# A change to a kernel

A Trainium2 kernel in raw Bass. Each change is traced through the code before it is run; then its result is given, and at the end why.

## The inputs

From the reference program:

~~~python
kernel_name = 'mk_seq_preln_d2_jaxref_r8_9b059a'
~~~

The reference program's inputs, by name, type and shape:

~~~text
L0_attn_x: bfloat16 [1, 2048, 256]
L0_attn_W_qkv: bfloat16 [256, 768]
L0_attn_b_qkv: bfloat16 [768]
L0_attn_W_out: bfloat16 [256, 256]
L0_attn_b_out: bfloat16 [256]
L0_ffn_router_w: float32 [2048, 256]
L0_ffn_router_b: float32 [2048]
L0_ffn_expert_w: float32 [8, 256, 256]
L0_ffn_expert_b: float32 [8, 256]
L1_attn_d_kv_w: float32 [64, 256]
L1_attn_d_kv_b: float32 [64]
L1_attn_u_k_w: float32 [2048, 64]
L1_attn_u_k_b: float32 [2048]
L1_attn_u_v_w: float32 [2048, 64]
L1_attn_u_v_b: float32 [2048]
L1_attn_d_q_w: float32 [64, 256]
L1_attn_d_q_b: float32 [64]
L1_attn_u_q_w: float32 [2048, 64]
L1_attn_u_q_b: float32 [2048]
L1_attn_qr_w: float32 [1024, 64]
L1_attn_qr_b: float32 [1024]
L1_attn_out_w: float32 [256, 2048]
L1_attn_out_b: float32 [256]
L1_ffn_SU_ug: float32 [256]
L1_ffn_SU_dp: float32 [1024]
L1_ffn_Wscale_ug: float32 [2048]
L1_ffn_Wscale_dp: float32 [256]
L1_ffn_W_up: float32 [1024, 256]
L1_ffn_W_gate: float32 [1024, 256]
L1_ffn_W_down: float32 [256, 1024]
~~~

## The kernel

This version passes the check below. Parts that the changes do not touch are left out, as marked.

~~~python
from contextlib import ExitStack
import concourse.bass as bass
import numpy as np
from concourse import mybir
F32 = mybir.dt.float32
BF16 = mybir.dt.bfloat16
F16 = mybir.dt.float16
F32R = mybir.dt.float32r
ACT = mybir.ActivationFunctionType
ALU = mybir.AluOpType
AX_X = mybir.AxisListType.X
P = 128
BANK = 512
EPS = 1e-5
MASKED = -1e30
class Chain:
    def __init__(self, sem):
        self.sem, self.n = sem, 0
    def next(self):
        self.n += 1
        return self.n
# ... lines 22 to 28 left out
def decoder_two_layers(nc, x_in, wq0, bq0, wk0, bk0, wv, bv, wout, bout, rwT, ewT, eb3, c_pick,
                       dlatT, blat, uq, uk, bq, uv, buv, qr1T, qr2T, br1, br2, outwT, outb,
                       su_ug, su_dp, ws_ug, ws_dp, wupT, wgateT, wdownT,
                       c_ident, c_mask, c_blocks, c_had, c_trig, out):
    T, D = x_in.shape[1], x_in.shape[2]
    NT, KD, NB = T // P, D // P, T // BANK
    NH, HD = 16, 16
    E, O = 8, D
    EO = E * O
    C, DH = 64, 128
    INTER = wupT.shape[1]
# ... lines 40 to 47 stand in the diff
        single = [ctx.enter_context(nc.psum_tensor(f"{n}{use}", [P, w * BANK], F32))
                  for n, w in (("psS", 4), ("psT", 1), ("psU", 1), ("psO", 1), ("psP", 1))]
        return single[0], single[1:3], single[3], single[4], [t[:, :].bitcast(BF16) for t in single[1:3]]
    eight = ExitStack()
    psS, psT, psO, psP, psTb = eight_banks(eight, 0)
    dve_step = Chain(sem("dve_step"))
    pool_step = Chain(sem("pool_step"))
    ident = sb(top, "ident", [P, P])
    identb = sb(top, "identb", [P, P], BF16)
    x2 = sb(top, "x2", [P, NT, D])
    rden = sb(top, "rden", [P, 2])
    def norm_tiles(ctx, tag):
        return (sb(ctx, f"stats{tag}", [P, NT, 6]), sb(ctx, f"mv{tag}", [P, NT, 2]), sb(ctx, f"rstd{tag}", [P, NT]))
    def norm_vector(tiles, x, h, var_ready, root_ready, rows_ready):
        stats, mv, rstd = tiles
        for t in range(NT):
            ins = dve.bn_stats(stats[:, t, :], x[:, t, :])
        ins.then_inc(dve_step.sem, 1)
        dve.wait_ge(dve_step.sem, dve_step.next())
        for t in range(NT):
            ins = dve.bn_aggr(mv[:, t, :], stats[:, t, :])
        ins.then_inc(dve_step.sem, 1)
        dve.wait_ge(dve_step.sem, dve_step.next())
        dve.tensor_scalar(rstd[:, :], mv[:, :, 1], EPS, None, ALU.add).then_inc(var_ready, 1)
        dve.wait_ge(root_ready, 1)
        dve.reciprocal(rstd[:, :], rstd[:, :]).then_inc(dve_step.sem, 1)
        dve.wait_ge(dve_step.sem, dve_step.next())
        for t in range(NT):
            dve.tensor_scalar(h[:, t, :], x[:, t, :], mv[:, t, 0:1], rstd[:, t:t + 1],
                              ALU.subtract, ALU.mult).then_inc(rows_ready, 1)
    def norm_scalar(tiles, var_ready, root_ready):
        rstd = tiles[2]
        act.wait_ge(var_ready, 1)
        act.activation(rstd[:, :], rstd[:, :], ACT.Sqrt).then_inc(root_ready, 1)
# ... lines 82 to 84 left out
    def turn_tensor(h, idn, dt, rows_ready, turned, by_vector, by_scalar):
        per = 4 if dt == F32 else 8
        groups = turn_jobs(per)
        for g, group in enumerate(groups):
            bank = psT[g % 2][:, :] if dt == F32 else psTb[g % 2]
            if g >= 2:
                pe.wait_ge((by_vector, by_scalar)[g % 2], g // 2)
            for n, (t, k) in enumerate(group):
                pe.wait_ge(rows_ready, t + 1)
                ins = pe.transpose(bank[:, n * P:(n + 1) * P], h[:, t, k * P:(k + 1) * P], idn)
            ins.then_inc(turned, 1)
        pe.wait_ge(by_vector, len(groups) // 2)
        pe.wait_ge(by_scalar, len(groups) // 2)
    def turn_vector(hT, dt, turned, by_vector):
        per = 4 if dt == F32 else 8
        for g, group in enumerate(turn_jobs(per)):
            bank = psT[g % 2][:, :] if dt == F32 else psTb[g % 2]
            t, k = group[0]
            if g % 2 == 0:
                dve.wait_ge(turned, g + 1)
                dve.tensor_copy(hT[:, k, t * P:(t + per) * P], bank[:, 0:per * P]).then_inc(by_vector, 1)
    def turn_scalar(hT, dt, turned, by_scalar):
        per = 4 if dt == F32 else 8
        for g, group in enumerate(turn_jobs(per)):
            bank = psT[g % 2][:, :] if dt == F32 else psTb[g % 2]
            t, k = group[0]
            if g % 2 == 1:
                act.wait_ge(turned, g + 1)
                act.copy(hT[:, k, t * P:(t + per) * P], bank[:, 0:per * P]).then_inc(by_scalar, 1)
    first_layer = ExitStack()
# ... lines 115 to 119 left out
    def first_attention():
        L = ExitStack()
        norm = norm_tiles(L, 0)
# ... lines 123 to 128 left out
        bq_b, bk_b = (sb(L, f"{n}_b", [P, PAIRS + 1], BF16) for n in ("bq", "bk"))
        bq_f, bk_f = (sb(L, f"{n}_f", [P, PAIRS + 1]) for n in ("bq", "bk"))
# ... lines 131 to 145 left out
        N = ExitStack()
# ... lines 147 to 157 left out
        var_ready, root_ready, rows_ready = sem("a_var"), sem("a_root"), sem("a_rows")
        turned, by_vector, by_scalar = sem("a_turned"), sem("a_byv"), sem("a_bys")
# ... lines 160 to 457 left out
        def gpsimd():
            pool.wait_ge(v_taken, NT)
            for (kind, *at), n in walked(order):
# ... lines 461 to 474 left out
                elif kind == "round":
                    part, = at
                    if part == 2:
                        continue
                    rows = slice(0, 96) if part == 0 else slice(64, 96)
# ... lines 480 to 492 left out
                elif kind == "shift":
# ... lines 494 to 496 left out
                    for h, rows in enumerate((slice(32, 64), slice(96, P))):
                        pool.tensor_tensor(qB[rows, h, c * BANK:(c + 1) * BANK].rearrange("p (r q) -> p r q", r=4),
                                           nmT[rows, c % 2:c % 2 + 1, :].broadcast_to([32, 4, P]), blocks[rows, :, :],
                                           ALU.mult).then_inc(shifted, 1)
                        pool.wait_ge(shifted, 2 * n["shift"] + h + 1)
        def sync():
            sp.dma_start(ident[:, :], c_ident).then_inc(loaded, 16)
            sp.dma_start(x1[:, :, :], x_in[0].rearrange("(t p) d -> p t d", p=P)).then_inc(loaded, 16)
            sp.dma_start(maskf[:, :], c_mask).then_inc(loaded, 16)
            sp.dma_start(rf[:, :, :], rwT.rearrange("(k p) n -> p k n", p=P)).then_inc(loaded_moe, 16)
            sp.dma_start(ef[:, :, :], ewT.rearrange("(k p) n -> p k n", p=P)).then_inc(loaded_moe, 16)
            sp.dma_start(bf[:, :], eb3).then_inc(loaded_moe, 16)
            sp.dma_start(pick[:, :, :], c_pick).then_inc(loaded_moe, 16)
# ... lines 510 to 512 left out
        tensor()
        gpsimd()
# ... lines 515 to 520 stand in the diff
        hB = sb(L, "hB", [P, NT, D], BF16)
        hBT = sb(L, "hBT", [P, KD, T], BF16)
# ... lines 523 to 532 left out
        var_ready, root_ready, rows_ready = sem("m_var"), sem("m_root"), sem("m_rows")
        turned, by_vector, by_scalar = sem("m_turned"), sem("m_byv"), sem("m_bys")
# ... lines 535 to 544 left out
        def tensor():
            turn_tensor(hB, identb[:, :], BF16, rows_ready, turned, by_vector, by_scalar)
            def logits(t):
                if t:
                    pe.wait_ge(logit_taken, 4 * t)
                for j in range(4):
                    cols = slice(j * BANK, (j + 1) * BANK)
# ... lines 552 to 625 left out
        def scalar():
# ... lines 627 to 647 left out
            def scale_experts(t):
# ... lines 649 to 651 left out
                for e in range(E // 2, E):
                    bank = (psO, psP)[e // 2 - 2]
                    act.wait_ge(expert_ready, 4 * t + e // 2 + 1)
                    act.activation(scaled[:, e - E // 2, :], bank[:, (e % 2) * O:(e % 2 + 1) * O], ACT.Copy,
                                   scale=csum[:, t % 2, e:e + 1]).then_inc(scaled_ready, 1)
# ... lines 657 to 666 left out
        def gpsimd():
            def over(t):
# ... lines 669 to 673 left out
                for m in range(2):
                    if t or m:
                        pool.wait_ge(above, 2 * t + m)
                    pool.tensor_tensor(sel[:, b, :, m, :], Lg[:, b, :, :],
                                       two[:, b, m:m + 1, :].broadcast_to([P, E, O]), ALU.subtract).then_inc(above, 1)
            def add_scaled(t):
                pool.wait_ge(mixed, t + 1)
                pool.wait_ge(above, 2 * min(t + 2, NT))
                for e in range(E // 2):
# ... lines 683 to 685 left out
                    pool.tensor_tensor(x2[:, t, :], x2[:, t, :], scaled[:, e, :], ALU.add).then_inc(added, 1)
# ... lines 687 to 692 left out
        scalar()
        tensor()
# ... lines 695 to 902 stand in the diff
        prob = sb(L, "prob", [P, 2, HB])
        parts = sb(L, "parts", [P, RING, 2, HB], F16)
        partsT = sb(L, "partsT", [P, RING, 2, HB // P, P], F16)
        beta_h = sb(L, "beta_h", [P, 1])
        both_sums = sb(L, "both_sums", [P, 2, 2, C])
        ctxp = sb(L, "ctxp", [P, NT, 2, 2 * C], F16)
        ctxT = sb(L, "ctxT", [P, 2, 2 * BATCH, P], F16)
        part = sb(L, "part", [P, D])
# ... lines 911 to 918 left out
        landed = [sem(f"b_landed{s}") for s in range(RING)]
# ... lines 920 to 943 left out
        def tensor():
# ... lines 945 to 961 left out
            def scores(n, g):
# ... lines 963 to 973 left out
                for m in range(2):
                    bank = psS[:, (2 * n + g) % 3, m * BANK:(m + 1) * BANK]
# ... lines 976 to 980 left out
            def context(n, g):
# ... lines 982 to 987 left out
                if g == 0 and outputs(n + 2 - LATER):
                    pe.wait_ge(out_taken, outputs(n + 2 - LATER))
# ... lines 990 to 995 left out
            def output(n):
                if not has_output(n):
                    return
                b, place = batch(n), n % BATCH
                pe.wait_ge(ctx_landed[b % 2], 16 * (b // 2 + 1))
                if n + LATER - 2 >= TILES:
                    pe.wait_ge(ctx_taken, TILES)
                if outputs(n):
# ... lines 1004 to 1010 stand in the diff
            for piece in range(12):
                project(0, piece)
            scores(0, 0)
            scores(0, 1)
            for n in range(TILES + LATER):
# ... lines 1016 to 1018 left out
                context(n - 2, 1)
                output(n - LATER)
# ... lines 1021 to 1032 stand in the diff
                cols = slice(j * BANK, (j + 1) * BANK)
                dve.wait_ge(piece_ready, 12 * head + piece + 1)
                if 4 * head + j:
                    dve.wait_ge(added_up, 4 * head + j)
                dve.scalar_tensor_tensor(out=rot[kind][:, :], in0=psP[:, :], scalar=br[kind][:, head:head + 1],
                                         in1=trig[:, kind, cols], op0=ALU.add, op1=ALU.mult).then_inc(rotated, 1)
            def rest(head, piece):
                slot = q_slot(head, piece // 3)
                dve.wait_ge(folded, 4 * head + piece // 3 + 1)
                dve.scalar_tensor_tensor(out=q_lo[latent, slot, :], in0=psP[latent, :], scalar=beta_h[latent, 0:1],
                                         in1=q_hi[latent, slot, :].bitcast(F32), op0=ALU.add,
                                         op1=ALU.subtract).then_inc(rested, 1)
# ... lines 1045 to 1153 left out
        def gpsimd():
# ... lines 1155 to 1182 left out
            def rest_keys(head, j):
                pool.wait_ge(round_done, 4 * head + j + 1)
                pool.tensor_tensor(k_lo[head % 2][rotary, j * BANK:(j + 1) * BANK], whole[latent, :],
                                   rounded[latent, :].bitcast(F32), ALU.subtract).then_inc(rests_done, 1)
                pool.wait_ge(rests_done, 8 * head + 2 * j + 2)
            def split(n):
                if not 0 <= n < TILES:
                    return
                head, i = divmod(n, NT)
                mean = both_sums[:, n % 2, 0, :]
                mine = slice(head % 2 * C, (head % 2 + 1) * C)
                pool.wait_ge(ctx_taken, n + 1)
                if head >= 2:
                    b = batch(n) - NT // BATCH
                    pool.wait_ge(ctx_landed[b % 2], 16 * (b // 2 + 1))
                pool.tensor_tensor(mean, mean, both_sums[:, n % 2, 1, :], ALU.add).then_inc(ctx_split, 1)
                pool.wait_ge(ctx_split, 3 * n + 1)
                pool.tensor_copy(ctxp[:, i, 0, mine], mean).then_inc(ctx_split, 1)
# ... lines 1201 to 1206 stand in the diff
                pool.wait_ge(out_taken, outputs(n) + 1)
                pool.tensor_tensor(x2[:, n % NT, :], x2[:, n % NT, :], part[:, :], ALU.add).then_inc(out_added, 1)
# ... lines 1209 to 1211 left out
            for j in range(NB):
# ... lines 1213 to 1216 left out
            for n in range(TILES + LATER + 1):
                head, i = n // NT + 1, n % NT
                j, turn = divmod(i - 2, 3)
# ... lines 1220 to 1225 stand in the diff
                if n < TILES:
                    pool.wait_ge(low_done, 2 * n + 1)
                if ahead and 2 <= i <= 13 and turn == 0:
                    add_up(head, j)
                if ahead and 2 <= i <= 13 and turn == 1:
                    rest_queries(head, j, 2 * (n + 1))
                if ahead and 2 <= i <= 13 and turn == 2:
                    rest_keys(head, j)
                split(n - 3)
        def sync():
            def turn_probabilities(n, g):
                s = half_at(n, g)
                sp.wait_ge(low_done, 2 * n + g + 1)
                if turns(n, g) > 1:
                    sp.wait_ge(pv_done, 2 * n + g + 1 - RING)
# ... lines 1241 to 1249 left out
            def turn_contexts(n):
# ... lines 1251 to 1256 left out
                sp.dma_start_transpose(ctxT[:, b % 2, :, :],
                                       ctxp[:, i:i + BATCH, :, :].rearrange("p t a c -> p (t a c)")).then_inc(ctx_landed[b % 2], 16)
# ... lines 1259 to 1273 left out
        nc.all_engine_barrier()
        banks.close()
# ... lines 1276 to 1281 stand in the diff
        hD = sb(L, "hD", [P, NT, D])
        hDT = [sb(L, f"hDT{q}", [P, KD, T], F32R) for q in range(2)]
# ... lines 1284 to 1296 left out
        var_ready, root_ready, rows_ready = sem("f_var"), sem("f_root"), sem("f_rows")
        scales_ready = sem("f_scales")
        up_ready, up_high, up_low = sem("f_up_ready"), sem("f_up_high"), sem("f_up_low")
        butterflied, turned, h_high, h_low = sem("f_butterfly"), sem("f_turned"), sem("f_h_high"), sem("f_h_low")
# ... lines 1301 to 1308 left out
        def sync():
            sp.dma_start(had[:, :, :], c_had.rearrange("s p n -> p s n")).then_inc(loaded, 16)
            for u, w in enumerate((wupT, wgateT)):
                sp.dma_start(wug[:, u, :, :], w.rearrange("(k p) n -> p k n", p=P)).then_inc(loaded, 16)
            sp.dma_start(wdn[:, :, :], wdownT.rearrange("(k p) n -> p k n", p=P)).then_inc(loaded, 16)
            sp.dma_start(su1[:, :], su_ug).then_inc(loaded, 16)
            sp.dma_start(su2[:, :], su_dp).then_inc(loaded, 16)
            sp.dma_start(wsc[:, :, :], ws_ug).then_inc(loaded, 16)
            sp.dma_start(wsd[:, :], ws_dp.partition_broadcast(P)).then_inc(loaded, 16)
            for t in range(NT):
                sp.wait_ge(out_added, t + 1)
                sp.dma_start(out[0, t * P:(t + 1) * P, :], ot[:, t % 2, :]).then_inc(stored[t % 2], 16)
            sp.wait_ge(stored[0], 16 * (NT // 2))
            sp.wait_ge(stored[1], 16 * (NT // 2))
# ... lines 1323 to 1414 left out
        def scalar():
# ... lines 1416 to 1430 left out
            for c in range(NB):
                for m in range(NI):
# ... lines 1433 to 1436 left out
                    act.activation(sg[:, b, :], psS[:, (2 * b + 1) * BANK:(2 * b + 2) * BANK], ACT.Silu,
                                   scale=wsc[:, 1, m:m + 1]).then_inc(silu_done, 1)
        def gpsimd():
            pool.wait_ge(loaded, LOADS)
            src, dst, done = wdn, wdnH, 0
            for h in halvings:
                a, o = (w[:, :, :].rearrange("p (b two h) n -> p b two (h n)", two=2, h=h) for w in (src, dst))
                for side, op in enumerate((ALU.add, ALU.subtract)):
                    if done:
                        pool.wait_ge(butterflied, done)
                    pool.tensor_tensor(o[:, :, side, :], a[:, :, 0, :], a[:, :, 1, :], op).then_inc(butterflied, 1)
                    done += 1
                src, dst = dst, src
        sync()
        vector()
        scalar()
# ... lines 1453 to 1462 stand in the diff
def kernel(**inputs):
    import numpy as np
# ... lines 1465 to 1467 left out
    T, D = a["L0_attn_x"].shape[1:]
    NH, HD, C, DH, E = 16, 16, 64, 128, 8
# ... lines 1470 to 1473 left out
    for name, w, b1 in (("q", W[:, 0:D], b[0:D]), ("k", W[:, D:2 * D], b[D:2 * D])):
        cols = np.zeros((D, NH // 2, 2, 64), w.dtype)
        cols[..., 0:HD] = w.reshape(D, NH // 2, 2, HD)
        rows = np.zeros((NH // 2, 2, 64), w.dtype)
# ... lines 1478 to 1486 left out
    both = np.zeros((3, 32, E * D), np.float32)
# ... lines 1488 to 1535 left out
~~~

## The check

Each version is built for the chip and then run in the instruction-level simulator with its race detector on. The run must end, and the outputs must be finite and agree with the reference within bounds. A version can fail by a data race, a semaphore race, a deadlock, NaN or inf, wrong values, a read of memory that it has not written, or a refusal by the build. The simulator fills memory that was never written with NaN and refuses most reads of bytes that still belong to an earlier tile. The race detector takes semaphore waits and drains, with what follows from them, as order. Queue order serves between TensorE's matmuls and transposes, except in the row-tile case below; on another engine it does not order a compute instruction's write after an earlier compute instruction's read, whatever the distance. It also counts as data races, when nothing orders them, two engines on one PSUM bank and 32-partition quadrant, reads included; two matmuls from different row tiles of one tiling mode into one bank and quadrant; and two Pool instructions in which different Q7 cores both read or both write the same 16 partitions, the cores being counted from each operand's start partition. A wait on an engine's compute instruction covers its earlier compute instructions. Most reads of SBUF or PSUM bytes last written under another tensor's name are refused, padding included.

## Change 1, to the kernel above

~~~diff
--- before.py
+++ after.py
@@ -40,8 +40,8 @@
     NI = INTER // P
     pe, dve, act, pool, sp = nc.tensor, nc.vector, nc.scalar, nc.gpsimd, nc.sync
     top = ExitStack()
-    def sb(ctx, name, shape, dt=F32):
-        return ctx.enter_context(nc.sbuf_tensor(name, shape, dt))
+    def sb(ctx, name, shape, dt=F32, side=None):
+        return ctx.enter_context(nc.sbuf_tensor(name, shape, dt, side=side))
     def sem(name):
         return top.enter_context(nc.semaphore(name))
     def eight_banks(ctx, use):
@@ -515,6 +515,41 @@
         nc.all_engine_barrier()
         M.close()
         L.close()
+    first_attention()
+    early = ExitStack()
+    trig = sb(early, "trig", [P, 2, T], side="right")
+    raw = ExitStack()
+    outw_s = sb(raw, "outw_s", [P, NH, D], side="right")
+    uv_s = sb(raw, "uv_s", [P, NH, C], side="right")
+    buv_s = sb(raw, "buv_s", [P, NH], side="right")
+    outb_s = sb(raw, "outb_s", [P, D], side="right")
+    blat_s = sb(raw, "blat_s", [P, 1], side="right")
+    dlat_s = sb(raw, "dlat_s", [P, KD, P], side="right")
+    uq_s = sb(raw, "uq_s", [P, NH, C], side="right")
+    uk_s = sb(raw, "uk_s", [P, NH, C], side="right")
+    bq_s = sb(raw, "bq_s", [P, NH], side="right")
+    qr_s = [sb(raw, f"qr_s{r}", [P, NH, C], side="right") for r in range(2)]
+    br_s = [sb(raw, f"br_s{r}", [P, NH], side="right") for r in range(2)]
+    second_loaded = sem("l_loaded")
+    SECOND_LOADS = 19 * 16
+    latent, rotary = slice(C, 2 * C), slice(0, C)
+    def load_second_weights():
+        sp.dma_start(outw_s[:, :, :], outwT.rearrange("(h p) n -> p h n", p=P)).then_inc(second_loaded, 16)
+        sp.dma_start(uv_s[:, :, :], uv.rearrange("(h p) n -> p h n", p=P)).then_inc(second_loaded, 16)
+        sp.dma_start(uq_s[:, :, :], uq.rearrange("(h p) n -> p h n", p=P)).then_inc(second_loaded, 16)
+        sp.dma_start(uk_s[:, :, :], uk.rearrange("(h p) n -> p h n", p=P)).then_inc(second_loaded, 16)
+        sp.dma_start(dlat_s[:, :, :], dlatT.rearrange("(k p) n -> p k n", p=P)).then_inc(second_loaded, 16)
+        sp.dma_start(blat_s[:, :], blat).then_inc(second_loaded, 16)
+        sp.dma_start(bq_s[:, :], bq).then_inc(second_loaded, 16)
+        sp.dma_start(buv_s[:, :], buv).then_inc(second_loaded, 16)
+        sp.dma_start(outb_s[:, :], outb.partition_broadcast(P)).then_inc(second_loaded, 16)
+        for rows in (rotary, latent):
+            for r, src in enumerate((qr1T, qr2T)):
+                sp.dma_start(qr_s[r][rows, :, :], src).then_inc(second_loaded, 16)
+            for r, src in enumerate((br1, br2)):
+                sp.dma_start(br_s[r][rows, :], src).then_inc(second_loaded, 16)
+            sp.dma_start(trig[rows, :, :], c_trig.rearrange("r p n -> p r n")).then_inc(second_loaded, 16)
+    load_second_weights()
     def mixture():
         L = ExitStack()
         norm = norm_tiles(L, 1)
@@ -695,208 +730,267 @@
         gpsimd()
         nc.all_engine_barrier()
         L.close()
+    mixture()
+    first_layer.close()
     def second_attention():
         nonlocal psS, psT, psO, psP, psTb, eight
         L = ExitStack()
         SCALE = float(DH + C) ** -0.5
         LIFT = 14.0
         KV_TOP = 1024.0
-        latent, rotary = slice(C, 2 * C), slice(0, C)
         lat_hi = sb(L, "lat_hi", [P, T], F32R)
         lat_lo = sb(L, "lat_lo", [P, T], F32R)
         KW, ONE, REST = 2 * C + 2, C, C + 2
         kv16 = sb(L, "kv16", [P, NT, KW], F16)
-        BT = [sb(L, f"BT{s}", [P, NH // 2, D], BF16) for s in range(3)]
+        BT_all = sb(L, "BT", [P, 3, NH // 2, D], BF16)
+        BT = [BT_all[:, s, :, :] for s in range(3)]
         fold_hi = sb(L, "fold_hi", [C, 1 + NH, C], F32R)
         fold_lo = sb(L, "fold_lo", [C, 1 + NH, C], F32R)
         beta = sb(L, "beta", [P, NH])
         qr_hi = [sb(L, f"qr_hi{r}", [P, NH, C], F32R) for r in range(2)]
         qr_lo = [sb(L, f"qr_lo{r}", [P, NH, C], F32R) for r in range(2)]
         br = [sb(L, f"br{r}", [P, NH]) for r in range(2)]
-        trig = sb(L, "trig", [P, 2, T])
-        def fold_weights():
-            N = ExitStack()
-            norm = norm_tiles(N, 2)
-            outw_s = sb(N, "outw_s", [P, NH, D])
-            uv_s = sb(N, "uv_s", [P, NH, C])
-            buv_s = sb(N, "buv_s", [P, NH])
-            outb_s = sb(N, "outb_s", [P, D])
-            blat_s = sb(N, "blat_s", [P, 1])
-            dlat_s = sb(N, "dlat_s", [P, KD, P])
-            uq_s = sb(N, "uq_s", [P, NH, C])
-            uk_s = sb(N, "uk_s", [P, NH, C])
-            bq_s = sb(N, "bq_s", [P, NH])
-            qr_s = [sb(N, f"qr_s{r}", [P, NH, C]) for r in range(2)]
-            hC = sb(N, "hC", [P, NT, D])
-            hCT = sb(N, "hCT", [P, KD, T])
-            latf = sb(N, "latf", [P, T])
-            lats = sb(N, "lats", [P, T])
-            BTf = sb(N, "BTf", [P, NH // 2, D])
-            top_kv = sb(N, "top_kv", [P, 2])
-            kv_unit = sb(N, "kv_unit", [P, 2])
-            loaded_first, loaded_more = sem("l_first"), sem("l_more")
-            var_ready, root_ready, rows_ready = sem("l_var"), sem("l_root"), sem("l_rows")
-            turned, by_vector, by_scalar = sem("l_turned"), sem("l_byv"), sem("l_bys")
-            lat_ready, lat_split = sem("l_lat_ready"), sem("l_lat_split")
-            kv_ready, kv_taken = sem("l_kv_ready"), sem("l_kv_taken")
-            bt_ready, bt_by_vector, bt_by_scalar = sem("l_bt_ready"), sem("l_bt_v"), sem("l_bt_a")
-            buv_ready, fold_ready, fold_taken, beta_ready = (sem("l_buv"), sem("l_fold"), sem("l_fold_taken"), sem("l_beta"))
-            FIRST, MORE = 6 * 16, 13 * 16
-            def sync():
-                sp.dma_start(dlat_s[:, :, :], dlatT.rearrange("(k p) n -> p k n", p=P)).then_inc(loaded_first, 16)
-                sp.dma_start(blat_s[:, :], blat).then_inc(loaded_first, 16)
-                sp.dma_start(uq_s[:, :, :], uq.rearrange("(h p) n -> p h n", p=P)).then_inc(loaded_more, 16)
-                sp.dma_start(uk_s[:, :, :], uk.rearrange("(h p) n -> p h n", p=P)).then_inc(loaded_more, 16)
-                sp.dma_start(bq_s[:, :], bq).then_inc(loaded_more, 16)
-                for r, src in enumerate((qr1T, qr2T)):
-                    for rows in (rotary, latent):
-                        sp.dma_start(qr_s[r][rows, :, :], src).then_inc(loaded_more, 16)
-                for r, src in enumerate((br1, br2)):
-                    for rows in (rotary, latent):
-                        sp.dma_start(br[r][rows, :], src).then_inc(loaded_more, 16)
-                for rows in (rotary, latent):
-                    sp.dma_start(trig[rows, :, :], c_trig.rearrange("r p n -> p r n")).then_inc(loaded_more, 16)
-                sp.dma_start(outw_s[:, :, :], outwT.rearrange("(h p) n -> p h n", p=P)).then_inc(loaded_first, 16)
-                sp.dma_start(uv_s[:, :, :], uv.rearrange("(h p) n -> p h n", p=P)).then_inc(loaded_first, 16)
-                sp.dma_start(buv_s[:, :], buv).then_inc(loaded_first, 16)
-                sp.dma_start(outb_s[:, :], outb.partition_broadcast(P)).then_inc(loaded_first, 16)
-            def tensor():
-                pe.wait_ge(loaded_first, FIRST)
-                turn_tensor(hC, ident[:, :], F32, rows_ready, turned, by_vector, by_scalar)
-                for j in range(NB):
-                    for k in range(KD):
-                        ins = pe.matmul(psS[:, j * BANK:(j + 1) * BANK], dlat_s[:, k, :], hCT[:, k, j * BANK:(j + 1) * BANK],
-                                        start=(k == 0), stop=(k == KD - 1))
-                ins.then_inc(lat_ready, 1)
-                pe.wait_ge(lat_split, 2)
-                for g in range(NT // 4):
-                    if g:
-                        pe.wait_ge(kv_taken, g)
-                    for m in range(4):
-                        ins = pe.transpose(psT[0][:, m * P:(m + 1) * P], lats[:, (4 * g + m) * P:(4 * g + m + 1) * P], ident[:, :])
-                    ins.then_inc(kv_ready, 1)
-                for h in range(NH):
-                    bank, taken = ((psO, bt_by_vector), (psT[1], bt_by_scalar))[h % 2]
-                    if h >= 2:
-                        pe.wait_ge(taken, h // 2)
-                    pe.matmul(bank[0:C, 0:D], uv_s[:, h, :], outw_s[:, h, :], start=True, stop=True).then_inc(bt_ready, 1)
-                for h in range(NH):
-                    ins = pe.matmul(psP[:, 0:D], buv_s[:, h:h + 1].broadcast_to([P, P]), outw_s[:, h, :],
-                                    start=(h == 0), stop=(h == NH - 1))
-                ins.then_inc(buv_ready, 1)
-                pe.wait_ge(loaded_more, MORE)
-                pe.wait_ge(bt_by_vector, NH // 2)
-                pe.wait_ge(bt_by_scalar, NH // 2)
-                pe.wait_ge(kv_taken, NT // 4)
-                for g in range(2):
-                    for m in range(8):
-                        ins = pe.matmul(psT[g][0:C, m * C:(m + 1) * C], uq_s[:, 8 * g + m, :], uk_s[:, 8 * g + m, :],
-                                        start=True, stop=True)
-                    ins.then_inc(fold_ready, 1)
-                pe.wait_ge(fold_taken, 2)
-                for h in range(NH):
-                    ins = pe.matmul(psP[0:C, h:h + 1], uk_s[:, h, :], bq_s[:, h:h + 1], start=True, stop=True)
-                ins.then_inc(beta_ready, 1)
-            def vector():
-                norm_vector(norm, x2, hC, var_ready, root_ready, rows_ready)
-                dve.wait_ge(loaded_first, FIRST)
-                turn_vector(hCT, F32, turned, by_vector)
-                dve.memset(lats[rotary, :], 0.0)
-                dve.memset(kv16[:, :, ONE:ONE + 1], 1.0)
-                dve.memset(kv16[:, :, ONE + 1:REST], 0.0)
-                dve.wait_ge(lat_ready, 1)
-                dve.tensor_scalar(latf[:, :], psS[:, :], blat_s[:, 0:1], None, ALU.add).then_inc(dve_step.sem, 1)
-                dve.wait_ge(dve_step.sem, dve_step.next())
-                dve.tensor_reduce(top_kv[latent, 0:1], latf[latent, :], AX_X, ALU.max, apply_absolute_value=True).then_inc(dve_step.sem, 1)
-                dve.tensor_copy(lat_hi[:, :], latf[:, :]).then_inc(dve_step.sem, 1)
-                dve_step.next()
-                dve.wait_ge(dve_step.sem, dve_step.next())
-                dve.tensor_scalar(kv_unit[latent, 0:1], top_kv[latent, 0:1], 1e-30, 1.0 / KV_TOP, ALU.max, ALU.mult).then_inc(dve_step.sem, 1)
-                dve.wait_ge(dve_step.sem, dve_step.next())
-                dve.tensor_copy(kv_unit[rotary, 0:1], kv_unit[latent, 0:1])
-                dve.reciprocal(kv_unit[latent, 1:2], kv_unit[latent, 0:1]).then_inc(dve_step.sem, 1)
-                dve.wait_ge(dve_step.sem, dve_step.next())
-                dve.tensor_scalar(lats[latent, :], latf[latent, :], kv_unit[latent, 1:2], None, ALU.mult).then_inc(lat_split, 1)
-                dve.tensor_tensor(lat_lo[:, :], latf[:, :], lat_hi[:, :].bitcast(F32), ALU.subtract).then_inc(lat_split, 1)
-                for g in range(NT // 4):
-                    dve.wait_ge(kv_ready, g + 1)
-                    kv = psT[0][:, :].rearrange("p (m c) -> p m c", c=P)[:, :, C:2 * C]
-                    dve.tensor_copy(kv16[:, 4 * g:4 * g + 4, 0:C], kv).then_inc(dve_step.sem, 1)
-                    dve.wait_ge(dve_step.sem, dve_step.next())
-                    dve.tensor_tensor(kv16[:, 4 * g:4 * g + 4, REST:KW], kv, kv16[:, 4 * g:4 * g + 4, 0:C],
-                                      ALU.subtract).then_inc(kv_taken, 1)
-                for h in range(0, NH, 2):
-                    dve.wait_ge(bt_ready, h + 1)
-                    dve.tensor_copy(BTf[0:C, h // 2, :], psO[0:C, 0:D]).then_inc(bt_by_vector, 1)
-                dve.wait_ge(bt_by_vector, NH // 2)
-                dve.wait_ge(bt_by_scalar, NH // 2)
-                dve.tensor_scalar(BTf[:, :, :], BTf[:, :, :], kv_unit[:, 0:1], None, ALU.mult).then_inc(dve_step.sem, 1)
-                dve.wait_ge(dve_step.sem, dve_step.next())
-                for part in range(3):
-                    dve.tensor_copy(BT[part][:, :, :], BTf[:, :, :]).then_inc(dve_step.sem, 1)
-                    dve.wait_ge(dve_step.sem, dve_step.next())
-                    if part < 2:
-                        dve.tensor_tensor(BTf[:, :, :], BTf[:, :, :], BT[part][:, :, :], ALU.subtract).then_inc(dve_step.sem, 1)
-                        dve.wait_ge(dve_step.sem, dve_step.next())
-                dve.wait_ge(buv_ready, 1)
-                dve.tensor_tensor(outb_s[:, :], psP[:, 0:D], outb_s[:, :], ALU.add).then_inc(dve_step.sem, 1)
-                dve.wait_ge(dve_step.sem, dve_step.next())
-                for t in range(NT):
-                    ins = dve.tensor_tensor(x2[:, t, :], x2[:, t, :], outb_s[:, :], ALU.add)
-                ins.then_inc(dve_step.sem, 1)
-                dve.wait_ge(dve_step.sem, dve_step.next())
-                dve.wait_ge(loaded_more, MORE)
-                for r in range(2):
-                    dve.tensor_scalar(qr_s[r][rotary, :, :], qr_s[r][rotary, :, :], -SCALE, None, ALU.mult)
-                    dve.tensor_scalar(br[r][rotary, :], br[r][rotary, :], -SCALE, None, ALU.mult).then_inc(dve_step.sem, 1)
-                    dve.wait_ge(dve_step.sem, dve_step.next())
-                    dve.tensor_copy(qr_hi[r][:, :, :], qr_s[r][:, :, :]).then_inc(dve_step.sem, 1)
-                    dve.wait_ge(dve_step.sem, dve_step.next())
-                    dve.tensor_tensor(qr_lo[r][:, :, :], qr_s[r][:, :, :], qr_hi[r][:, :, :].bitcast(F32),
-                                      ALU.subtract).then_inc(dve_step.sem, 1)
-                    dve.wait_ge(dve_step.sem, dve_step.next())
-                dve.tensor_scalar(fold_hi[:, 0, :], ident[0:C, 0:C], 0.0, None, ALU.mult)
-                dve.tensor_scalar(fold_lo[:, 0, :], ident[0:C, 0:C], 0.0, None, ALU.mult)
-                for g in range(2):
-                    dve.wait_ge(fold_ready, g + 1)
-                    heads = slice(1 + 8 * g, 9 + 8 * g)
-                    src = psT[g][0:C, :].rearrange("p (h c) -> p h c", c=C)
-                    dve.tensor_scalar(fold_hi[:, heads, :], src, -SCALE, None, ALU.mult).then_inc(dve_step.sem, 1)
-                    dve.wait_ge(dve_step.sem, dve_step.next())
-                    dve.scalar_tensor_tensor(out=fold_lo[:, heads, :], in0=src, scalar=-SCALE,
-                                             in1=fold_hi[:, heads, :].bitcast(F32), op0=ALU.mult,
-                                             op1=ALU.subtract).then_inc(fold_taken, 1)
-                    dve.wait_ge(fold_taken, g + 1)
-                dve.wait_ge(beta_ready, 1)
-                dve.tensor_scalar(beta[latent, :], psP[0:C, 0:NH], -SCALE, None, ALU.mult).then_inc(dve_step.sem, 1)
-                dve.wait_ge(dve_step.sem, dve_step.next())
-            def scalar():
-                norm_scalar(norm, var_ready, root_ready)
-                turn_scalar(hCT, F32, turned, by_scalar)
-                for h in range(1, NH, 2):
-                    act.wait_ge(bt_ready, h + 1)
-                    act.copy(BTf[C:2 * C, h // 2, :], psT[1][0:C, 0:D]).then_inc(bt_by_scalar, 1)
-            sync()
-            vector()
-            scalar()
-            tensor()
-            nc.all_engine_barrier()
-            N.close()
-        fold_weights()
-        QS, RING = 5, 4
+        bias_row = sb(L, "bias_row", [P, D])
+        k_hi = [sb(L, f"k_hi{b}", [P, T], F32R) for b in range(2)]
+        k_lo = [sb(L, f"k_lo{b}", [P, T], F32R) for b in range(2)]
+        wr_hi = [sb(L, f"wr_hi{r}", [P, P], F32R) for r in range(2)]
+        wr_lo = [sb(L, f"wr_lo{r}", [P, P], F32R) for r in range(2)]
         HB = 2 * BANK
-        BATCH, LATER = 4, 9
         eight.close()
         banks = ExitStack()
         psS = banks.enter_context(nc.psum_tensor("psS6", [P, 3, HB], F32))
         psO = banks.enter_context(nc.psum_tensor("psOb", [P, BANK], F32))
         psP = banks.enter_context(nc.psum_tensor("psPb", [P, BANK], F32))
-        k_hi = [sb(L, f"k_hi{b}", [P, T], F32R) for b in range(2)]
-        k_lo = [sb(L, f"k_lo{b}", [P, T], F32R) for b in range(2)]
+        def prepare():
+            N = ExitStack()
+            stats, mv, rstd = norm_tiles(N, 2)
+            minus_mean = sb(N, "minus_mean", [P, NT])
+            scale_col = sb(N, "scale_col", [P, 1])
+            hC = sb(N, "hC", [P, NT, D])
+            hCT = sb(N, "hCT", [P, KD, T])
+            kvs = sb(N, "kvs", [P, T])
+            BTf = BT_all[:, 1:3, :, :].rearrange("p s m n -> p (s m n)").bitcast(F32).rearrange("p (m n) -> p m n", n=D)
+            BTr = hC[:, 0:NH // 2, :]
+            top_kv = sb(N, "top_kv", [P, NB + 1])
+            kv_unit = sb(N, "kv_unit", [P, 2])
+            PER = NT // NB
+            six = [psS[:, b // 2, b % 2 * BANK:(b % 2 + 1) * BANK] for b in range(6)]
+            var_ready, root_ready, mean_ready = sem("l_var"), sem("l_root"), sem("l_mean")
+            rows_v, rows_a = sem("l_rows_v"), sem("l_rows_a")
+            bt_ready, bt_taken, fold_ready, fold_high, fold_low = (sem("l_bt"), sem("l_bt_taken"), sem("l_fold"),
+                                                                   sem("l_fold_high"), sem("l_fold_low"))
+            small_ready, scale_ready, qr_high = sem("l_small"), sem("l_scale"), sem("l_qr_high")
+            turned, turned_v, turned_a = sem("l_turned"), sem("l_turned_v"), sem("l_turned_a")
+            lat_ready, lat_high, lat_kv, lat_low = sem("l_lat"), sem("l_lat_high"), sem("l_lat_kv"), sem("l_lat_low")
+            unit_ready, kv_scaled, kv_ready, kv_high = sem("l_unit"), sem("l_kv_scaled"), sem("l_kv"), sem("l_kv_high")
+            cleared, bt_scaled, bt_rest, bt_mid = sem("l_cleared"), sem("l_bt_scaled"), sem("l_bt_rest"), sem("l_bt_mid")
+            def tensor():
+                pe.wait_ge(second_loaded, SECOND_LOADS)
+                for g in range(8):
+                    m, odd = divmod(g, 2)
+                    if g >= 4:
+                        pe.wait_ge(bt_taken, g - 3)
+                    for s in range(2):
+                        h = 4 * m + 2 * s + odd
+                        ins = pe.matmul(six[g % 4][0:C, s * D:(s + 1) * D], uv_s[:, h, :], outw_s[:, h, :], start=True, stop=True)
+                    ins.then_inc(bt_ready, 1)
+                for g in range(2):
+                    for m in range(8):
+                        ins = pe.matmul(six[4 + g][0:C, m * C:(m + 1) * C], uq_s[:, 8 * g + m, :], uk_s[:, 8 * g + m, :],
+                                        start=True, stop=True)
+                    ins.then_inc(fold_ready, 1)
+                for h in range(NH):
+                    pe.matmul(psP[:, 0:D], buv_s[:, h:h + 1].broadcast_to([P, P]), outw_s[:, h, :],
+                              start=(h == 0), stop=(h == NH - 1))
+                for h in range(NH):
+                    ins = pe.matmul(psP[0:C, D + h:D + h + 1], uk_s[:, h, :], bq_s[:, h:h + 1], start=True, stop=True)
+                ins.then_inc(small_ready, 1)
+                def turn(j):
+                    for k in range(KD):
+                        bank = six[2 * (j % 2) + k]
+                        if j < 2:
+                            pe.wait_ge(bt_taken, 8)
+                        else:
+                            pe.wait_ge((turned_v, turned_a)[k], j - 1)
+                        for m in range(PER):
+                            t = PER * j + m
+                            pe.wait_ge((rows_v, rows_a)[t % 2], t // 2 + 1)
+                            ins = pe.transpose(bank[:, m * P:(m + 1) * P], hC[:, t, k * P:(k + 1) * P], ident[:, :])
+                        ins.then_inc(turned, 1)
+                def latents(j):
+                    pe.wait_ge(turned_v, j + 1)
+                    pe.wait_ge(turned_a, j + 1)
+                    if j < 2:
+                        pe.wait_ge(fold_low, j + 1)
+                    else:
+                        pe.wait_ge(lat_low, j - 1)
+                        pe.wait_ge(lat_kv, j - 1)
+                    for k in range(KD):
+                        ins = pe.matmul(six[4 + j % 2], dlat_s[:, k, :], hCT[:, k, j * BANK:(j + 1) * BANK],
+                                        start=(k == 0), stop=(k == KD - 1))
+                    ins.then_inc(lat_ready, 1)
+                turn(0)
+                for j in range(NB):
+                    if j + 1 < NB:
+                        turn(j + 1)
+                    latents(j)
+                pe.wait_ge(cleared, 1)
+                pe.wait_ge(kv_scaled, 1)
+                for g in range(NB):
+                    for m in range(PER):
+                        t = PER * g + m
+                        ins = pe.transpose(six[g][:, m * P:(m + 1) * P], kvs[:, t * P:(t + 1) * P], ident[:, :])
+                    ins.then_inc(kv_ready, 1)
+            def vector():
+                dve.memset(scale_col[rotary, :], -SCALE)
+                dve.memset(scale_col[latent, :], 1.0).then_inc(scale_ready, 1)
+                for t in range(NT):
+                    ins = dve.bn_stats(stats[:, t, :], x2[:, t, :])
+                ins.then_inc(dve_step.sem, 1)
+                dve.wait_ge(dve_step.sem, dve_step.next())
+                for t in range(NT):
+                    ins = dve.bn_aggr(mv[:, t, :], stats[:, t, :])
+                ins.then_inc(dve_step.sem, 1)
+                dve.wait_ge(dve_step.sem, dve_step.next())
+                dve.tensor_scalar(rstd[:, :], mv[:, :, 1], EPS, None, ALU.add).then_inc(var_ready, 1)
+                dve.wait_ge(root_ready, 1)
+                dve.reciprocal(rstd[:, :], rstd[:, :]).then_inc(dve_step.sem, 1)
+                dve.wait_ge(dve_step.sem, dve_step.next())
+                dve.scalar_tensor_tensor(out=minus_mean[:, :], in0=mv[:, :, 0], scalar=-1.0, in1=rstd[:, :],
+                                         op0=ALU.mult, op1=ALU.mult).then_inc(mean_ready, 1)
+                for t in range(0, NT, 2):
+                    dve.tensor_scalar(hC[:, t, :], x2[:, t, :], mv[:, t, 0:1], rstd[:, t:t + 1],
+                                      ALU.subtract, ALU.mult).then_inc(rows_v, 1)
+                def fold_rest(g):
+                    heads = slice(1 + 8 * g, 9 + 8 * g)
+                    dve.wait_ge(fold_high, g + 1)
+                    dve.scalar_tensor_tensor(out=fold_lo[:, heads, :], in0=six[4 + g][0:C, :].rearrange("p (h c) -> p h c", c=C),
+                                             scalar=-SCALE, in1=fold_hi[:, heads, :].bitcast(F32), op0=ALU.mult,
+                                             op1=ALU.subtract).then_inc(fold_low, 1)
+                def take_turned(j):
+                    dve.wait_ge(turned, 2 * j + 1)
+                    dve.tensor_copy(hCT[:, 0, j * BANK:(j + 1) * BANK], six[2 * (j % 2)]).then_inc(turned_v, 1)
+                def latent_rest(j):
+                    cols = slice(j * BANK, (j + 1) * BANK)
+                    dve.wait_ge(lat_kv, j + 1)
+                    dve.scalar_tensor_tensor(out=lat_lo[:, cols], in0=six[4 + j % 2], scalar=blat_s[:, 0:1],
+                                             in1=lat_hi[:, cols].bitcast(F32), op0=ALU.add, op1=ALU.subtract).then_inc(lat_low, 1)
+                    dve.tensor_reduce(top_kv[latent, j:j + 1], lat_hi[latent, cols].bitcast(F32), AX_X, ALU.max,
+                                      apply_absolute_value=True).then_inc(dve_step.sem, 1)
+                    dve_step.next()
+                fold_rest(0)
+                fold_rest(1)
+                for r in range(2):
+                    dve.wait_ge(qr_high, r + 1)
+                    dve.scalar_tensor_tensor(out=qr_lo[r][:, :, :], in0=qr_s[r][:, :, :], scalar=scale_col[:, 0:1],
+                                             in1=qr_hi[r][:, :, :].bitcast(F32), op0=ALU.mult,
+                                             op1=ALU.subtract).then_inc(dve_step.sem, 1)
+                    dve_step.next()
+                    if r == 0:
+                        take_turned(0)
+                for r in range(2):
+                    dve.tensor_scalar(br[r][:, :], br_s[r][:, :], scale_col[:, 0:1], None, ALU.mult).then_inc(dve_step.sem, 1)
+                    dve_step.next()
+                for j in range(NB):
+                    if j + 1 < NB:
+                        take_turned(j + 1)
+                    latent_rest(j)
+                dve.wait_ge(dve_step.sem, dve_step.n)
+                dve.tensor_reduce(top_kv[latent, NB:NB + 1], top_kv[latent, 0:NB], AX_X, ALU.max).then_inc(dve_step.sem, 1)
+                dve.wait_ge(dve_step.sem, dve_step.next())
+                dve.tensor_scalar(kv_unit[latent, 0:1], top_kv[latent, NB:NB + 1], 1e-30, 1.0 / KV_TOP, ALU.max,
+                                  ALU.mult).then_inc(dve_step.sem, 1)
+                dve.wait_ge(dve_step.sem, dve_step.next())
+                dve.reciprocal(kv_unit[latent, 1:2], kv_unit[latent, 0:1]).then_inc(dve_step.sem, 1)
+                dve.tensor_copy(kv_unit[rotary, 0:1], kv_unit[latent, 0:1]).then_inc(unit_ready, 1)
+                dve.wait_ge(dve_step.sem, dve_step.next())
+                dve.wait_ge(lat_kv, NB)
+                dve.tensor_scalar(kvs[latent, :], kvs[latent, :], kv_unit[latent, 1:2], None, ALU.mult).then_inc(kv_scaled, 1)
+                dve.wait_ge(small_ready, 1)
+                dve.tensor_scalar(beta[latent, :], psP[0:C, D:D + NH], -SCALE, None, ALU.mult)
+                dve.tensor_tensor(bias_row[:, :], psP[:, 0:D], outb_s[:, :], ALU.add)
+                for g in range(NB):
+                    dve.wait_ge(kv_high, g + 1)
+                    kv = six[g].rearrange("p (m c) -> p m c", c=P)[:, :, C:2 * C]
+                    ins = dve.tensor_tensor(kv16[:, PER * g:PER * (g + 1), REST:KW], kv, kv16[:, PER * g:PER * (g + 1), 0:C],
+                                            ALU.subtract)
+                dve.wait_ge(bt_scaled, 1)
+                dve.scalar_tensor_tensor(out=BTr, in0=BTf, scalar=kv_unit[:, 0:1], in1=BT[0],
+                                         op0=ALU.mult, op1=ALU.subtract).then_inc(bt_rest, 1)
+                dve.wait_ge(bt_mid, 1)
+                dve.tensor_tensor(BT[2], BTr, BT[1], ALU.subtract).then_inc(dve_step.sem, 1)
+                dve.wait_ge(dve_step.sem, dve_step.next())
+            def scalar():
+                act.wait_ge(second_loaded, SECOND_LOADS)
+                act.wait_ge(scale_ready, 1)
+                for r in range(2):
+                    act.activation(qr_hi[r][:, :, :], qr_s[r][:, :, :], ACT.Copy, scale=scale_col[:, 0:1]).then_inc(qr_high, 1)
+                for g in range(8):
+                    m, odd = divmod(g, 2)
+                    act.wait_ge(bt_ready, g + 1)
+                    act.copy(BTf[odd * C:(odd + 1) * C, 2 * m:2 * m + 2, :],
+                             six[g % 4][0:C, :].rearrange("p (s n) -> p s n", n=D)).then_inc(bt_taken, 1)
+                for g in range(2):
+                    act.wait_ge(fold_ready, g + 1)
+                    act.activation(fold_hi[:, 1 + 8 * g:9 + 8 * g, :], six[4 + g][0:C, :].rearrange("p (h c) -> p h c", c=C),
+                                   ACT.Copy, scale=-SCALE).then_inc(fold_high, 1)
+                act.wait_ge(var_ready, 1)
+                act.activation(rstd[:, :], rstd[:, :], ACT.Sqrt).then_inc(root_ready, 1)
+                act.wait_ge(mean_ready, 1)
+                for t in range(1, NT, 2):
+                    act.activation(hC[:, t, :], x2[:, t, :], ACT.Identity, bias=minus_mean[:, t:t + 1],
+                                   scale=rstd[:, t:t + 1]).then_inc(rows_a, 1)
+                def take_turned(j):
+                    act.wait_ge(turned, 2 * j + 2)
+                    act.copy(hCT[:, 1, j * BANK:(j + 1) * BANK], six[2 * (j % 2) + 1]).then_inc(turned_a, 1)
+                def latent_high(j):
+                    cols = slice(j * BANK, (j + 1) * BANK)
+                    act.wait_ge(lat_ready, j + 1)
+                    act.activation(lat_hi[:, cols], six[4 + j % 2], ACT.Identity, bias=blat_s[:, 0:1]).then_inc(lat_high, 1)
+                    act.activation(kvs[latent, cols], six[4 + j % 2][latent, :], ACT.Identity,
+                                   bias=blat_s[latent, 0:1]).then_inc(lat_kv, 1)
+                take_turned(0)
+                for j in range(NB):
+                    if j + 1 < NB:
+                        take_turned(j + 1)
+                    latent_high(j)
+                act.wait_ge(unit_ready, 1)
+                for g in range(NB):
+                    act.wait_ge(kv_ready, g + 1)
+                    act.copy(kv16[:, PER * g:PER * (g + 1), 0:C],
+                             six[g].rearrange("p (m c) -> p m c", c=P)[:, :, C:2 * C]).then_inc(kv_high, 1)
+                act.activation(BT[0], BTf, ACT.Copy, scale=kv_unit[:, 0:1]).then_inc(bt_scaled, 1)
+                act.wait_ge(bt_rest, 1)
+                act.copy(BT[1], BTr).then_inc(bt_mid, 1)
+            def gpsimd():
+                pool.memset(kv16[:, :, ONE:ONE + 1], 1.0)
+                pool.memset(kv16[:, :, ONE + 1:REST], 0.0).then_inc(pool_step.sem, 1)
+                pool.wait_ge(pool_step.sem, pool_step.next())
+                pool.memset(kvs[rotary, :], 0.0).then_inc(cleared, 1)
+                pool.wait_ge(cleared, 1)
+                for j in range(NB):
+                    cols = slice(j * BANK, (j + 1) * BANK)
+                    pool.wait_ge(lat_high, j + 1)
+                    pool.wait_ge(lat_low, j + 1)
+                    for b in range(2):
+                        for dst, src in ((k_hi[b], lat_hi), (k_lo[b], lat_lo)):
+                            if pool_step.n:
+                                pool.wait_ge(pool_step.sem, pool_step.n)
+                            pool.tensor_copy(dst[latent, cols], src[latent, cols].bitcast(F32)).then_inc(pool_step.sem, 1)
+                            pool_step.next()
+                pool.wait_ge(pool_step.sem, pool_step.n)
+            vector()
+            scalar()
+            tensor()
+            gpsimd()
+            nc.all_engine_barrier()
+            N.close()
+            raw.close()
+        prepare()
+        QS, RING = 5, 4
+        BATCH, LATER = 4, 9
         q_hi = sb(L, "q_hi", [P, QS, BANK], F32R)
         q_lo = sb(L, "q_lo", [P, QS, BANK], F32R)
-        wr_hi = [sb(L, f"wr_hi{r}", [P, P], F32R) for r in range(2)]
-        wr_lo = [sb(L, f"wr_lo{r}", [P, P], F32R) for r in range(2)]
         rot = [sb(L, f"rot{r}", [P, BANK]) for r in range(2)]
         whole = sb(L, "whole", [P, BANK])
         rounded = sb(L, "rounded", [P, BANK], F32R)
@@ -1004,7 +1098,7 @@
                     pe.wait_ge(out_taken, outputs(n))
                 terms = [(0, 2), (1, 1), (0, 1), (1, 0), (0, 0)]
                 for s, (a, w) in enumerate(terms):
-                    ins = pe.matmul(psO[:, BANK // 2:BANK], ctxT[:, b % 2, 2 * place + a, :], BT[w][:, n // (2 * NT), :],
+                    ins = pe.matmul(psO[:, BANK // 2:BANK], ctxT[:, b % 2, 2 * place + a, :], BT_all[:, w, n // (2 * NT), :],
                                     start=(s == 0), stop=(s == len(terms) - 1))
                 ins.then_inc(out_ready, 1)
             pe.wait_ge(filled, 1)
@@ -1021,12 +1115,10 @@
                 if n < TILES and piece_at(n) is not None:
                     project(n // NT + 1, piece_at(n))
         def vector():
-            for b in range(2):
-                dve.tensor_copy(k_hi[b][latent, :], lat_hi[latent, :].bitcast(F32))
-                dve.tensor_copy(k_lo[b][latent, :], lat_lo[latent, :].bitcast(F32)).then_inc(dve_step.sem, 1)
-                dve.wait_ge(dve_step.sem, dve_step.next())
             for w in (*wr_hi, *wr_lo):
                 ins = dve.tensor_scalar(w[:, :], ident[:, :], 0.0, None, ALU.mult)
+            dve.tensor_scalar(fold_hi[:, 0, :], ident[0:C, 0:C], 0.0, None, ALU.mult)
+            ins = dve.tensor_scalar(fold_lo[:, 0, :], ident[0:C, 0:C], 0.0, None, ALU.mult)
             ins.then_inc(filled, 1)
             def rotate(head, piece):
                 j, kind = divmod(piece, 3)
@@ -1201,6 +1293,9 @@
                 pool.wait_ge(ctx_split, 3 * n + 2)
                 pool.tensor_tensor(ctxp[:, i, 1, mine], mean, ctxp[:, i, 0, mine], ALU.subtract).then_inc(ctx_split, 1)
                 pool.wait_ge(ctx_split, 3 * n + 3)
+            def add_bias(t):
+                pool.tensor_tensor(x2[:, t, :], x2[:, t, :], bias_row[:, :], ALU.add).then_inc(pool_step.sem, 1)
+                pool.wait_ge(pool_step.sem, pool_step.next())
             def add(n):
                 if not has_output(n):
                     return
@@ -1220,6 +1315,8 @@
                 ahead = n < TILES and head < NH
                 if n < TILES:
                     pool.wait_ge(low_done, 2 * n)
+                if n < NT:
+                    add_bias(n)
                 add(n - LATER - 1)
                 if ahead and i == 14 and head + 1 < NH:
                     take_weights(head + 1)
@@ -1276,6 +1373,8 @@
         eight = ExitStack()
         psS, psT, psO, psP, psTb = eight_banks(eight, 1)
         L.close()
+        early.close()
+    second_attention()
     def gated():
         L = ExitStack()
         norm = norm_tiles(L, 3)
@@ -1453,10 +1552,6 @@
         tensor()
         gpsimd()
         L.close()
-    first_attention()
-    mixture()
-    first_layer.close()
-    second_attention()
     gated()
     eight.close()
     top.close()
~~~

### Trace

1. The diff by hunk.
 - `sb` gains `side`.
 - After `first_attention()`: `trig` (stack `early`) and the raw weights (stack `raw`) go on the right. There are new DMAs on `second_loaded`, and the slices `latent` and `rotary` move out.
 - `fold_weights` becomes `prepare`. `BT` becomes `BT_all`, and `bias_row` is new. `k_*` and `wr_*` are allocated earlier, and `psS6`/`psOb`/`psPb` exist before `prepare`. About 29 semaphores replace 19.
 - `output` indexes `BT_all`.
 - The main `vector` loses the key copies and gains the zeroing of `fold_*[:, 0, :]`.
 - The main `gpsimd` gains `add_bias`.
 - The closes and calls move.

2. Load count. Nine DMAs stand before the loop, and each of two `rows` passes issues 2+2+1 = 5, so 19 in all; `SECOND_LOADS = 19 * 16` agrees. PE and ACT both wait for the full count. DVE has no such wait. It reads `qr_s` and `br_s` after `qr_high`, `blat_s` after `lat_kv`, and `outb_s` after `small_ready`, each raised by an engine that waited. The main phase reads `trig` after the barrier. Are the right-side bytes still in use when the DMAs land? `first_attention` ends in `all_engine_barrier` before its closes, and these tensors stay live through the mixture.

3. Space. T=2048, D=256, NT=16, NB=4, KD=2 follow from the loops and banks. In `prepare`:
 - Top is 512+256+16384+32 = 17184.
 - `L` is 16384 (lat) + 4160 + 12288 + 8704 + 64 + 16384 + 128 + 1024 + 32768 + 2048 = 93952.
 - `N` is 576+64+32+16384+16384+8192+64 = 41696.
 - The right side is 16384+16384+4096+64+1024+32+1024+8192+64+8192+128 = 55584.
 The sum is 208416 B against about 208 KiB, so about 4,400 B remain.
 In the main phase `raw` is gone: 17184 + 93952 + 16384 (trig) + 20480 + 8192 (rot, whole, rounded) + 8192 + 32768 + 32 + 1024 + 8192 + 4096 + 1024 = 211520 B. That is 1024 more than before, with about 1,300 B left, less whatever lines 911 to 918 hold. The mixture carries 55584 B more, and its own total cannot be formed. Space stays an open risk, with no failure shown.

4. PE weight products. Group g uses `six[g % 4]`, and from g=4 waits `bt_taken` ≥ g-3: g=4 needs 1, which frees bank 0; g=7 needs 4, which frees bank 3. Heads are h=4m+2s+odd, so h//2=2m+s, which matches `2 * m:2 * m + 2`. The fold products go to `six[4]` and `six[5]`. In `psP`, does `start=True` on columns D+h spoil the bias sum? The Trainium skill's page "PSUM — Partial Sum Buffer" says that flag clears bits, not data, and the bias group has ended. It closes.

5. Normalisation. `rstd` goes DVE, then ACT (`var_ready`/`root_ready`), then DVE. `minus_mean` follows the reciprocal's wait. Even rows of `hC` come from DVE (`rows_v`) and odd rows from ACT (`rows_a`, after `mean_ready`). PE waits `(rows_v, rows_a)[t % 2], t // 2 + 1`: t=0 needs 1, t=15 needs 8, and each side makes 8.

6. Turn and latent loop. The PE order is turn 0, turn 1, lat 0, turn 2, lat 1, turn 3, lat 2, lat 3. Banks for turn j are 2(j%2)+k. At j=0 the wait is `bt_taken` 8; at j=2 `turned_v`/`turned_a` ≥ 1; at j=3, 2. DVE waits `turned` 2j+1 and ACT 2j+2. `latents(0)` waits `fold_low` 1, `latents(2)` waits `lat_low` 1 and `lat_kv` 1. Can ACT and DVE meet on `six[4 + j % 2]`? DVE waits `lat_kv, j + 1`, after both ACT reads. ACT's order take 0, take 1, high 0, take 2, high 1 and DVE's take 0, take 1, rest 0, take 2 match PE, with no cycle. Early on, ACT needs only `scale_ready`, DVE's second instruction, so the wait on `root_ready` ends too.

7. Maximum and scaling. Four reductions raise `dve_step`; `dve.wait_ge(dve_step.sem, dve_step.n)` covers them. `kv_unit` steps are each waited. `kvs` has latent rows from ACT (`lat_kv` NB) and rotary rows from Pool (`cleared`); PE waits `cleared` and `kv_scaled`. The kv transposes reuse banks 0 to 3, whose readers ended by `latents(3)`, which waited both `turned_*` at 4. ACT reads on `kv_ready`, DVE on `kv_high`.

8. `BTf` lies on `BT[1]` and `BT[2]`: 2·8·256 bf16 elements are 2048 F32. Does a write overtake a read? ACT reads `BTf` into `BT[0]`, raising `bt_scaled`; DVE reads it into `BTr`, raising `bt_rest`; only then does ACT write `BT[1]`, raising `bt_mid`, and DVE write `BT[2]`. Every write follows every read. `BTr` lies on `hC[:, 0:8, :]`, read last by PE before `kv_ready`, which precedes `bt_scaled`. The access closes on that chain.

9. Pool. The memsets start at partition 0, and the key copies start at 64 on other partitions' cores. `pool.wait_ge(cleared, 1)` stands between them, and every copy is preceded by a wait on `pool_step.n`. Each copy also follows `lat_high` and `lat_low`. Pool touches SBUF alone.

10. Operands. ACT `Copy` with a column scale is already used in the mixture; the `Identity` calls take [P,1] biases. DVE takes at most one PSUM input per instruction, and its SBUF pairs start in one quadrant. Scaling matches: `scale_col` is -SCALE on rotary rows and 1 on latent rows.

11. Main phase. `filled` now rides on the `fold_lo` zeroing, the last of the DVE run, so it covers the earlier fills; PE waits `filled, 1` before `project`. Key latent rows are ready by the barrier. `add_bias(n)` runs for n=0..15, with its own wait after it. `bias_row` was written by DVE before the final `dve_step` wait and the barrier. The earliest possible `add(n)` comes at trip 10, when its row 0 already has its bias and Pool has waited. What does Pool do just before `add_bias(3)`? `add_up` at n=2, whose body is left out, and from n=3 `split` ends in a wait. `add_bias` starts every operand at partition 0, so it uses native cores; a conflict would need an unwaited shifted instruction in a body that is not printed, such as `add_up`.

12. Weighing. Nothing printed fails. The riskiest new access is the `BT[1]` write over `BTf`, closed by `act.wait_ge(bt_rest, 1)`. What remains is the unprinted mixture total, the roughly 1,300 B in the main phase and the body of `add_up`. The forecast is a pass, with a build refusal for space as the next candidate.

Verdict before the run: it passes the check (chance of passing: 77 in 100).

### Result

The version passed the check. It also gave the right result on a Trainium2 chip.

## Why change 1 passed

A near version failed with a data race:

~~~text
PsumBankConflict: PSUM bank conflict (core 0): DVE READ(psS6) and the earlier Activation READ(psS6) both use PSUM bank 4, partitions 64-95, and nothing orders them: the earlier instruction is Activation instruction #818 and engine DVE is only synchronized with Activation instructions through #817.
Prior Instruction I-12343 : ACT Activation out=[dt.float32@kvs_set+131072:[[2048, 64], [1, 512]]] in=[dt.float32@psS6_set+198656:[[3072, 64], [1, 512]], dt.float32@blat_s_set+64:[[1, 64], [1, 1]], 1, 0] func=ActivationFunctionType.Identity  update:S[l_lat_kv]++1
[cut]
~~~

From that version to this one:

~~~diff
--- before.py
+++ after.py
@@ -873,5 +873,5 @@
                 def latent_rest(j):
                     cols = slice(j * BANK, (j + 1) * BANK)
-                    dve.wait_ge(lat_high, j + 1)
+                    dve.wait_ge(lat_kv, j + 1)
                     dve.scalar_tensor_tensor(out=lat_lo[:, cols], in0=six[4 + j % 2], scalar=blat_s[:, 0:1],
                                              in1=lat_hi[:, cols].bitcast(F32), op0=ALU.add, op1=ALU.subtract).then_inc(lat_low, 1)
@@ -965,6 +965,8 @@
             def gpsimd():
                 pool.memset(kv16[:, :, ONE:ONE + 1], 1.0)
-                pool.memset(kv16[:, :, ONE + 1:REST], 0.0)
+                pool.memset(kv16[:, :, ONE + 1:REST], 0.0).then_inc(pool_step.sem, 1)
+                pool.wait_ge(pool_step.sem, pool_step.next())
                 pool.memset(kvs[rotary, :], 0.0).then_inc(cleared, 1)
+                pool.wait_ge(cleared, 1)
                 for j in range(NB):
                     cols = slice(j * BANK, (j + 1) * BANK)
~~~

The easiest place to break is the bank that two ACT reads share with one DVE read. In `latent_high(j)`, ACT reads `six[4 + j % 2]` twice: into `lat_hi`, raising `lat_high`, and its `latent` rows into `kvs`, raising `lat_kv`. In `latent_rest(j)`, DVE reads the same bank into `lat_lo`.

The near version had `dve.wait_ge(lat_high, j + 1)`, which covers only ACT's first read. Its message names the second: an Identity activation into `kvs` that updates `l_lat_kv`. The input offset is 198656 = 64·3072 + 2048, and 2048/512 is bank 4. The output offset is 131072 = 64·2048, so this is column 0, j = 0. DVE was ordered only through Activation #817, and the read is #818.

The passing line, `dve.wait_ge(lat_kv, j + 1)`, waits for the second read; ACT's earlier one is covered with it. PE reuses the bank only after `lat_low` and `lat_kv`.

The deciding rule is in the check and the message: two engines on one bank and quadrant count as a conflict, reads included. The page "PSUM — Partial Sum Buffer" agrees: ScalarE and VectorE reads that overlap there raise `PSUM_COLLISION` and mostly return wrong data. The near version on a chip: not run.

The trace in hindsight. The forecast was right. Step 6 decided it: it asked whether ACT and DVE meet on `six[4 + j % 2]` and closed that with `lat_kv, j + 1`.

Step 6 is false in "ACT needs only `scale_ready`": before `var_ready`, ACT also waits for `second_loaded`, `bt_ready` and `fold_ready`.

Step 9 holds in "on other partitions' cores": the `kv16` memsets cover all 128 partitions, so cores 4 to 7 write 64 to 127, which the copies give to cores 0 to 3. The waits it quotes order them.

The space sums recount exactly. The mixture's total, lines 911 to 918 and the body of `add_up` were left out; the pass settles those doubts for the build and the check.

To carry over. When an engine reads one PSUM bank and quadrant twice and raises a different semaphore after each read, check that another engine that then reads that bank and quadrant is ordered after the later read, even though all are reads.
